# A change to a kernel

A Trainium2 kernel in raw Bass. Each change is traced through the code before it is run; then its result is given, and at the end why.

## The inputs

The reference program's inputs, by name, type and shape:

~~~text
x: float32 [32, 56, 128]
ctx_1024: float32 [32, 1500, 128]
L0_attn_w_qkv: float32 [128, 384]
L0_attn_proj_matrix: float32 [16, 8, 32]
L0_attn_w_out: float32 [128, 128]
L0_attn_b_out: float32 [128]
L0_xattn_Wq: float32 [128, 128]
L0_xattn_bq: float32 [128]
L0_xattn_Wk: float32 [128, 128]
L0_xattn_bk: float32 [128]
L0_xattn_Wv: float32 [128, 128]
L0_xattn_bv: float32 [128]
L0_xattn_Wo: float32 [128, 128]
L0_xattn_bo: float32 [128]
L0_ffn_W1: float32 [128, 512]
L0_ffn_b1: float32 [512]
L0_ffn_quantum_phases: float32 [512]
L0_ffn_quantum_weights_real: float32 [512]
L0_ffn_quantum_weights_imag: float32 [512]
L0_ffn_W2: float32 [512, 128]
L0_ffn_b2: float32 [128]
~~~

## The kernel

This version passes the check below. Parts that the changes do not touch are left out, as marked.

~~~python
from contextlib import ExitStack
import numpy as np
import concourse.bass as bass
from concourse import mybir
F32 = mybir.dt.float32
F16 = mybir.dt.float16
ALU = mybir.AluOpType
ACT = mybir.ActivationFunctionType
AX = mybir.AxisListType
P = 128
B, N, D = 32, 56, 128
S = 1500
# ... lines 13 to 16 left out
QUADS = B // 8
# ... lines 18 to 20 left out
HQ = H * N
KP = 125
KT = S // KP
KC = 3
CH = S // KC
MB = HQ // P
NM = MB * KC
# ... lines 28 to 30 left out
RING = 3
# ... lines 32 to 42 left out
for _name, _w in (("ident", P), ("wqT", P), ("wkT", P), ("wv", P), ("proj", H * FEAT), ("w_out", P),
# ... lines 44 to 46 left out
                  ("bk", 1), ("bv", 1), ("b1", 4), ("theta", 4), ("wr", 4), ("wi", 4)):
# ... lines 48 to 51 left out
def wait_past(engine, semaphore, count):
    if not isinstance(count, int) or count > 0:
        engine.wait_ge(semaphore, count)
def settle(engine, counter):
    engine.nop().then_inc(counter, 1)
STORE_ORDER = (0, 1, 3, 2)
END_SLOT = 2
X2T_STEPS = (2, 4, 6)
FBUF = 4
# ... lines 61 to 90 stand in the diff
    order = [("K", c) for c in range(KC)] + [("V", c) for c in range(KC)] + [("M", j) for j in range(NM)]
    return 2 + (order + [("X", 0)]).index((kind, i)) % 4
# ... lines 93 to 95 left out
        def w(name):
            at, width = PACK[name]
            return pack[:, at:at + width]
# ... lines 99 to 111 left out
def ln_stats(dve, src, stats, mv, sems, q):
    stats_done, var_ready, settled = sems
    for p in range(4):
        last = dve.bn_stats(stats[:, p, :], src[:, p * D:(p + 1) * D])
    last.then_inc(stats_done, 1)
    dve.wait_ge(stats_done, q + 1)
    settle(dve, settled)
    for p in range(4):
        last = dve.bn_aggr(mv[:, p, :], stats[:, p, :])
    last.then_inc(var_ready, 1)
def ln_apply(dve, src, dst, mv, std, rstd, std_ready, rstd_ready, q):
# ... lines 123 to 125 left out
    for p in range(4):
        last = dve.tensor_scalar(dst[:, p * D:(p + 1) * D], src[:, p * D:(p + 1) * D],
                                 mv[:, p, 0:1], rstd[:, p:p + 1], ALU.subtract, ALU.mult)
    return last
def decoder_block(nc, ctx_dram, x_dram, pack_dram, out_dram, m):
    pack, w, ident, eps, b2_all, wslots = (m[k] for k in ("pack", "w", "ident", "eps", "b2_all", "wslots"))
# ... lines 132 to 138 stand in the diff
        def sem(name):
            return stack.enter_context(nc.semaphore(name))
        wqp, wkp = sb("wqp", [P, H * FEAT]), sb("wkp", [P, H * FEAT])
        WkH, WkL = sb("WkH", [P, P], F16), sb("WkL", [P, P], F16)
        WvH, WvL = sb("WvH", [P, P], F16), sb("WvL", [P, P], F16)
# ... lines 144 to 161 left out
        qh = sb("qh", [P, B * SLOT], F16)
        ql = sb("ql", [P, B * SLOT], F16)
        q_stack = sb("q_stack", [96, G, B * SLOT], F16)
# ... lines 165 to 184 left out
        sp_settled, pool_settled, dve_settled = sem("sp_settled"), sem("pool_settled"), sem("dve_settled")
        mask_kv = w("maskKV").rearrange("p (e a c) -> p e a c", e=1, a=1).to_broadcast([P, 2, 8, 32])
# ... lines 187 to 193 stand in the diff
        v_ext = [sb(f"v_ext{i}", [P, KT, G, 48]) for i in range(2)]
        probs = sb("probs", [P, PBUF, HQ])
        mx = sb("mx", [P, NM])
        mrow = sb("mrow", [P, MB])
        m16, mT = sb("m16", [P, MB], F16), sb("mT", [MB, P], F16)
        ident16 = sb("ident16", [P, P], F16)
# ... lines 200 to 203 left out
        ready = {k: sem(f"unit_{k}") for k in "KVMXRY"}
        kh_done, kl_done, v_done, mx_done = sem("kh_done"), sem("kl_done"), sem("v_done"), sem("mx_done")
        m_fold, m_cast, m_ready, m_placed = sem("m_fold"), sem("m_cast"), sem("m_ready"), sem("m_placed")
        qd_ready, qm_ready, k_stacked = sem("qd_ready"), sem("qm_ready"), sem("k_stacked")
        s_ready, p_ready, pv_done = sem("s_ready"), sem("p_ready"), sem("pv_done")
        o_copied, r_inv, o_ready, y_added = sem("o_copied"), sem("r_inv"), sem("o_ready"), sem("y_added")
# ... lines 210 to 220 left out
        ln_stats_done, ln_var, ln_std, ln_rstd = ([sem(f"ln{k}_{what}") for k in (2, 3)]
# ... lines 222 to 228 left out
        UNITS = QUADS * G
        LAST = QUADS - 1
# ... lines 231 to 242 stand in the diff
                sp.dma_start(pack[:, 0:PACK_FIRST], pack_dram[:, 0:PACK_FIRST]).then_inc(pack_first, 16)
                sp.wait_ge(x_zeroed, 1)
                for e in range(2):
                    sp.dma_start(x_pairs[SLOT * e:SLOT * e + N, 0:4, :], x_view[e, :, 0:4, :]
                                 ).then_inc(x_first, 16)
                sp.dma_start(pack[:, PACK_FIRST:], pack_dram[:, PACK_FIRST:]).then_inc(pack_rest, 16)
                for e in range(2):
                    sp.dma_start(x_pairs[SLOT * e:SLOT * e + N, 4:, :], x_view[e, :, 4:, :]
                                 ).then_inc(x_rest, 16)
                def load(n, buf):
                    src = ctx_dram[bass.ds(n, 1), :, :].rearrange("o d s -> d (o s)")
                    sp.dma_start(c_in[:, buf, :], src).then_inc(c_loaded[buf], 16)
                load(0, 0)
                load(1, 1)
                def stack_q(q):
                    sp.wait_ge(ql_done, q + 1)
                    settle(sp, sp_settled)
                    wait_past(sp, q_stacked, q * 192)
                    if not isinstance(q, int):
                        settle(sp, sp_settled)
                    for c, part in enumerate((qh, ql, qh)):
                        for g in range(G):
                            sp.dma_start(q_stack[32 * c:32 * c + 32, g, bass.ds(q * QT, QT)],
                                         part[32 * g:32 * g + 32, bass.ds(q * QT, QT)]).then_inc(q_stacked, 16)
                stack_q(0)
                with sp.Fori(1, QUADS - 1) as q:
                    stack_q(q)
# ... lines 270 to 276 stand in the diff
                def place_m(n, u):
                    sp.wait_ge(m_ready, n + 1)
                    settle(sp, sp_settled)
                    sp.dma_start(q_diag[u][96:97, :].rearrange("o (r c) -> o r c", c=P), mT[:, :]).then_inc(m_placed, 16)
                sp.wait_ge(init, INIT)
                stack_k(0, 0)
                load(2, 0)
                sp.wait_ge(c_split, 2)
# ... lines 285 to 287 left out
                def body(b, u, stage2, load4):
                    if load4:
                        sp.wait_ge(c_split, b + 3)
                        settle(sp, sp_settled)
                        load(b + 4, u)
                    if stage2:
                        wait_past(sp, s_ready, b * KT)
                        settle(sp, sp_settled)
                        stack_k(b + 1, 1 - u)
                        place_m(b + 1, 1 - u)
                for b in range(2):
                    body(b, b, True, True)
                with sp.Fori(1, (B - 4) // 2) as i:
                    for u in range(2):
                        body(i * 2 + u, u, True, True)
                for b in range(B - 4, B):
                    body(b, b % 2, b + 1 < B, b + 4 < B)
                for count, q in enumerate(STORE_ORDER):
                    sp.wait_ge(out_ready, count + 1)
                    for e in range(2):
                        sp.dma_start(out_view[q, e, :, :, :],
                                     x_all[SLOT * e:SLOT * e + N, q, :].rearrange("r (p d) -> r p d", p=4)
                                     ).then_inc(stored, 16)
                sp.wait_ge(stored, QUADS * 32)
            @block.gpsimd
            def _(pool):
# ... lines 314 to 328 left out
                def add_b_out(q):
# ... lines 330 to 334 left out
                    nc.gpsimd.tensor_tensor(
                        xres[:, :].rearrange("p (a d) -> p a d", a=4), x_quad(q).rearrange("p (a d) -> p a d", a=4),
                        b_all[:, :].rearrange("p (o d) -> p o d", o=1).to_broadcast([P, 4, D]),
                        ALU.add).then_inc(xres_ready, 1)
# ... lines 339 to 344 left out
                def split(n, buf, half):
                    pool.wait_ge(c_loaded[buf], half * 16 + 16)
                    settle(pool, pool_settled)
                    nc.gpsimd.tensor_copy(c_hl[:, buf, 0, 0:S], c_in[:, buf, :]).then_inc(c_hi, 1)
                    pool.wait_ge(c_hi, n + 1)
                    nc.gpsimd.tensor_tensor(c_hl[:, buf, 1, 0:S], c_in[:, buf, :], c_hl[:, buf, 0, 0:S],
                                            ALU.subtract).then_inc(c_split, 1)
# ... lines 352 to 382 left out
                pool.wait_ge(ready["V"], KC)
                split(2, 0, 1)
                pool.wait_ge(q_stacked, 192 * QUADS)
                def body(b, pair, u, s1, s2, s3):
                    if s2:
                        wait_past(pool, s_ready, b * KT)
                        settle(pool, pool_settled)
                        diag_q(b + 1, 1 - u)
                    if s1:
                        pool.wait_ge(ready["M"], (b + 1) * NM)
                        settle(pool, pool_settled)
                        max_q(b + 2, u)
                    if s3:
                        pool.wait_ge(ready["V"], b * KC + 2 * KC)
                        split(b + 3, 1 - u, pair + 1 + u)
# ... lines 398 to 404 left out
                def add_b2(q):
                    pool.wait_ge(x2T_ps, q + 1)
                    xs = x_all[:, q, :].rearrange("p (a d) -> p a d", a=4)
                    nc.gpsimd.tensor_tensor(xs, xs, b2_all[:, :].rearrange("p (o d) -> p o d", o=1
                                                                           ).to_broadcast([P, 4, D]),
                                            ALU.add).then_inc(x2b_done, 1)
                for q in range(LAST):
                    add_b2(q)
                for k in range(UNITS):
                    pool.wait_ge(whole_ready, k + 1)
                    nc.gpsimd.tensor_tensor(turns[:, k % FBUF, :], turns[:, k % FBUF, :], whole[:, k % FBUF, :],
                                            ALU.subtract).then_inc(frac_ready, 1)
                add_b2(LAST)
            @block.scalar
            def _(act):
# ... lines 420 to 447 left out
                def denominators(q):
                    act.wait_ge(at_ps, q + 1)
                    nc.scalar.activation(den[:, :], banks[7], ACT.Identity, bias=eps_z[:, 0:1]).then_inc(den_done, 1)
# ... lines 451 to 456 left out
                def q_hi(q):
                    act.wait_ge(q_ps, q + 1)
                    nc.scalar.activation(qh[:, bass.ds(q * QT, QT)], banks[1], ACT.Identity,
                                         bias=w("bq")).then_inc(qh_done, 1)
                def exp(b, t):
                    act.wait_ge(s_ready, b * KT + t + 1)
                    wait_past(act, pv_done, b * KT + t - PBUF + 1)
                    nc.scalar.activation(probs[0:KP, t % PBUF, :].rearrange("p (a c) -> p a c", a=2),
                                         scores[t % 2][0:KP, :, 0:2 * GC], ACT.Exp, scale=SCALE).then_inc(p_ready, 1)
                def v_copy(n, i, u, bank):
                    act.wait_ge(ready["V"], n * 3 + i + 1)
                    nc.scalar.copy(v_ext[u][0:KP, 4 * i:4 * i + 4, :, 8:40],
                                   bank[0:KP, :].rearrange("p (t j c) -> p t j c", t=4, j=G)).then_inc(v_done, 1)
                def m_copy(n, bank):
# ... lines 471 to 482 stand in the diff
                with act.Fori(1, QUADS - 1) as q:
                    front(q, True, True)
# ... lines 485 to 494 stand in the diff
                act.wait_ge(turns_in, 1)
                nc.scalar.activation(ang[:, 3:5, :], ang[:, 1:3, :], ACT.Sin, scale=TWO_PI_BELOW).then_inc(sin_done, 1)
                root(QUADS - 1)
                x1_T(QUADS - 1)
# ... lines 499 to 519 stand in the diff
                                         bias=eps[:, 0:1]).then_inc(ln_std[k], 1)
                def x2_T(q):
# ... lines 522 to 528 stand in the diff
                body(B - 2, 0, False, True)
                root_f(0, 0, 4 * LAST, 1)
                body(B - 1, 1, False, False)
                def turn(k):
                    act.wait_ge(h_ps, k + 1)
                    nc.scalar.activation(turns[:, k % FBUF, :], banks[k % G], ACT.Identity,
# ... lines 535 to 537 left out
                for k in range(UNITS):
# ... lines 539 to 544 left out
                    if k == ROOT_UNIT:
                        root_f(0, 4 * LAST, 4 * QUADS, 2)
                    if k == ROOT_UNIT + 2:
                        x2_T(LAST)
                root_f(1, 0, 4 * LAST, LAST)
                root_f(1, 4 * LAST, 4 * QUADS, QUADS)
            @block.tensor
            def _(pe):
                pe.wait_ge(pack_first, 16)
                for i, name in enumerate(("wqT", "wkT")):
# ... lines 555 to 643 left out
                def unit(kind, i, n, u, bank, before):
                    if before is not None:
                        held, j, k = before
                        pe.wait_ge(DONE[held], k * PER[held] + j + 1)
                    if kind == "K":
                        if i == 0:
                            pe.wait_ge(c_split, n + 1)
                        for k, (wt, part) in enumerate(((WkH, 0), (WkH, 1), (WkL, 0))):
                            last = nc.tensor.matmul(bank[:, 0:CH], wt[:, :], c_hl[:, u, part, i * CH:(i + 1) * CH],
                                                    start=(k == 0), stop=(k == 2))
                    elif kind == "V":
                        for j in range(4):
                            at = (4 * i + j) * KP
# ... lines 657 to 669 stand in the diff
                    elif kind == "R":
                        pe.wait_ge(o_copied, n + 1)
                        nc.tensor.matmul(bank[:, 0:3 * N], w("selA"), o_sb[:, u, 0:3 * N], start=True, stop=True)
                        last = nc.tensor.matmul(bank[:, 3 * N:GC], w("selB"), o_sb[:, u, 3 * N:GC], start=True,
                                                stop=True)
                    else:
                        pe.wait_ge(o_ready, n * 2 + 2)
# ... lines 677 to 683 stand in the diff
                        pe.wait_ge(qd_ready, b + 1)
                        pe.wait_ge(m_placed, (b + 1) * 16)
                    wait_past(pe, p_ready, b * KT + t - 1)
# ... lines 687 to 691 left out
                def pv(b, t, u):
                    if t == 0:
                        pe.wait_ge(v_done, b * 3 + 3)
                        wait_past(pe, o_copied, b)
                    pe.wait_ge(p_ready, b * KT + t + 1)
                    for j in range(G):
                        at = j * GC
                        nc.tensor.matmul(O[32 * j:32 * j + 32, 0:3 * N], v_ext[u][0:KP, t, j, 0:32],
                                         probs[0:KP, t % PBUF, at:at + 3 * N], start=(t == 0), stop=(t == KT - 1),
                                         skip_group_check=True)
                    for j in range(G):
                        at = j * GC
                        last = nc.tensor.matmul(O[32 * j:32 * j + 16, 3 * N:GC], v_ext[u][0:KP, t, j, 32:48],
# ... lines 705 to 737 stand in the diff
                    for p in range(4):
                        last = nc.tensor.transpose(X2T_BANK[:, p * P:(p + 1) * P], x_all[:, q, p * D:(p + 1) * D],
                                                   ident)
                    last.then_inc(x2T_ps, 1)
                def hidden(k):
                    q, g = divmod(k, G)
# ... lines 744 to 748 left out
                def project(k):
                    q, g = divmod(k, G)
# ... lines 751 to 757 left out
                    if g == G - 1:
                        last.then_inc(f_ps, 1)
# ... lines 760 to 767 stand in the diff
                pe.wait_ge(pack_rest, 16)
                pe.wait_ge(split_done, 2)
# ... lines 770 to 772 left out
                early("K", 0, [0])
                queries(QUADS - 2)
                early("K", 0, range(1, KC))
                early("V", 0, range(KC))
                early("M", 0, range(0, 4))
                attend(QUADS - 1)
                early("M", 0, range(4, 8))
                out_projection(QUADS - 1)
                early("M", 0, range(8, 16))
                x1_T(QUADS - 1)
                early("M", 0, range(16, 19))
                queries(QUADS - 1)
                early("M", 0, range(19, NM))
                early("X", 0, [0])
                early("K1", 1, range(KC))
# ... lines 788 to 800 stand in the diff
                        unit("R", 0, B - 1, 1, ring[END_SLOT], None)
                        unit("Y", 0, B // 2 - 1, 0, ring[END_SLOT], None)
                    if k == ROOT_UNIT + 5:
                        x2_T(LAST)
# ... lines 805 to 809 left out
            def _(dve):
# ... lines 811 to 819 left out
                dve.memset(c_hl[:, :, :, S:S + 4], 0.0).then_inc(c_zeroed, 1)
                def feature(q, u):
# ... lines 822 to 827 left out
                    dve.scalar_tensor_tensor(dst, e_buf[:, u % 4, :], 1.0, relu_buf[:, u % 4, :], ALU.min,
                                             ALU.add).then_inc(feat_done, 1)
                def residual(q):
                    dve.wait_ge(yo_ps, q + 1)
                    dve.wait_ge(xres_ready, q + 1)
                    dve.tensor_tensor(xr[:, :], banks[1], xres[:, :], ALU.add).then_inc(xr_done, 1)
# ... lines 834 to 846 left out
                def q_lo(q):
                    dve.wait_ge(qh_done, q + 1)
                    dve.scalar_tensor_tensor(ql[:, bass.ds(q * QT, QT)], banks[1], w("bq"),
                                             qh[:, bass.ds(q * QT, QT)], ALU.add, ALU.subtract).then_inc(ql_done, 1)
# ... lines 851 to 877 left out
                for name, hi, lo in (("WkT", WkH, WkL), ("WvT", WvH, WvL)):
                    dve.tensor_tensor(lo[:, :], w(name), hi[:, :], ALU.subtract).then_inc(split_done, 1)
                for t in k_stack:
                    dve.memset(t[0:96, :, S:S + 4], 0.0).then_inc(init, 1)
                dve.memset(o_n[:, :, :, :], 0.0).then_inc(init, 1)
                steps = [0]
                def chain(ins):
                    ins.then_inc(c_step, 1)
                    steps[0] += 1
                    dve.wait_ge(c_step, steps[0])
# ... lines 888 to 890 left out
                chain(dve.tensor_scalar(n, n, ROUND, -ROUND, ALU.add, ALU.add))
                chain(dve.scalar_tensor_tensor(theta_r[:, :], n, -C1, theta, ALU.mult, ALU.add))
                chain(dve.scalar_tensor_tensor(theta_r[:, :], n, -C2, theta_r[:, :], ALU.mult, ALU.add))
                chain(dve.scalar_tensor_tensor(theta_r[:, :], n, -C3, theta_r[:, :], ALU.mult, ALU.add))
                chain(dve.tensor_scalar(f0, theta_r[:, :], INV2PI, None, ALU.mult))
                chain(dve.scalar_tensor_tensor(u_bias[:, :], w("b1"), 0.1 * INV2PI, f0, ALU.mult, ALU.add))
                chain(dve.tensor_scalar(f0, f0, 0.5, -0.5, ALU.min, ALU.max))
                chain(dve.tensor_scalar(f1, f0, 0.25, None, ALU.add))
                chain(dve.tensor_scalar(n, f1, ROUND, -ROUND, ALU.add, ALU.add))
                dve.tensor_tensor(f1, f1, n, ALU.subtract).then_inc(turns_in, 1)
                front(1, True)
# ... lines 902 to 918 stand in the diff
                                      ALU.max).then_inc(m_fold, 1)
                    dve.wait_ge(m_fold, n + 1)
                    wait_past(dve, ready["X"], n)
                    dve.tensor_scalar(m16[:, 0:MB], mrow[:, :], -1.0 / SHIFT, None, ALU.mult).then_inc(m_cast, 1)
                def invert(b, u, bank):
                    dve.wait_ge(ready["R"], b + 1)
                    dve.reciprocal(r_sb[:, u, :], bank[:, 0:GC]).then_inc(r_inv, 1)
                def scale_o(b, u):
                    dve.wait_ge(r_inv, b + 1)
                    dve.tensor_tensor(o_n[:, :, u, 0:N], o_sb[:, u, :].rearrange("p (s n) -> p s n", s=4),
                                      r_sb[:, u, :].rearrange("p (s n) -> p s n", s=4), ALU.mult).then_inc(o_ready, 1)
                def add_y(pair, bank):
                    dve.wait_ge(ready["Y"], pair + 1)
                    xs = x_pairs[:, bass.ds(pair, 1), :].rearrange("p o d -> p (o d)")
                    dve.tensor_tensor(xs, bank[:, 0:D], xs, ALU.add).then_inc(y_added, 1)
                def o_copy(b, u):
# ... lines 935 to 944 stand in the diff
                    m_max(0, i, banks[early_bank("M", i)])
                    if i == 3:
# ... lines 947 to 950 left out
                    if i == 12:
                        normalise(QUADS - 1)
# ... lines 953 to 959 stand in the diff
                chain(dve.tensor_tensor(ang[:, 5, :], ang[:, 5, :], ang[:, 6, :], ALU.add))
                chain(dve.scalar_tensor_tensor(s_coef[:, :], ang[:, 5, :], 0.1, w("wi"), ALU.mult, ALU.mult))
                def stats_of(k, pairs):
                    for a in pairs:
                        last = dve.bn_stats(stats_f[:, a, :], x_pairs[:, a, :])
                    last.then_inc(ln_stats_done[k], 1)
                def variances(k, pairs, count):
                    dve.wait_ge(ln_stats_done[k], count)
                    for a in pairs:
                        last = dve.bn_aggr(mv_f[:, k, a, :], stats_f[:, a, :])
                    last.then_inc(ln_var[k], 1)
                def invert_std(k, pairs, count):
                    dve.wait_ge(ln_std[k], count)
                    dve.reciprocal(rstd_f[:, k, pairs[0]:pairs[-1] + 1], std_f[:, k, pairs[0]:pairs[-1] + 1]
                                   ).then_inc(ln_rstd[k], 1)
                    dve.wait_ge(ln_rstd[k], count)
                def normalised(k, q):
                    for a in range(4 * q, 4 * q + 4):
                        last = dve.tensor_scalar(x_pairs[:, a, :], x_pairs[:, a, :], mv_f[:, k, a, 0:1],
                                                 rstd_f[:, k, a:a + 1], ALU.subtract, ALU.mult)
# ... lines 980 to 1013 stand in the diff
                body(B - 1, B // 2 - 1, 1, False, False, True)
                def rounded(k):
                    dve.wait_ge(turns_ready, k + 1)
                    wait_past(dve, frac_ready, k - FBUF + 1)
                    dve.tensor_scalar(whole[:, k % FBUF, :], turns[:, k % FBUF, :], ROUND, -ROUND, ALU.add,
                                      ALU.add).then_inc(whole_ready, 1)
                def modulated(k):
                    dve.wait_ge(sine_ready, k + 1)
                    dve.scalar_tensor_tensor(z[:, k % FBUF, :], sine[:, k % FBUF, :], s_coef[:, k % G:k % G + 1],
                                             banks[k % G], ALU.mult, ALU.add).then_inc(z_ready, 1)
                def relu(k):
# ... lines 1025 to 1027 left out
                    dve.tensor_scalar(hid[k // G % 2][:, k % G, :], z[:, k % FBUF, :], w("b1")[:, k % G:k % G + 1], 0.0,
                                      ALU.add, ALU.max).then_inc(hid_ready, 1)
                def sum3(q):
                    dve.wait_ge(f_ps, q + 1)
                    dve.wait_ge(x2b_done, q + 1)
                    dve.tensor_tensor(x_all[:, q, :], F_BANKS[q % 2], x_all[:, q, :], ALU.add).then_inc(y_done, 1)
                    dve.wait_ge(y_done, q + 1)
                    pairs = range(4 * q, 4 * q + 4)
# ... lines 1036 to 1041 stand in the diff
                scale_o(B - 1, 1)
                for k in range(UNITS):
                    modulated(k)
# ... lines 1045 to 1047 left out
                    if k == 0:
                        add_y(last_pair, ring[END_SLOT])
                    if k == 1:
                        dve.wait_ge(y_added, last_pair + 1)
                        stats_of(0, last_quad)
                        variances(0, last_quad, 2)
                    if k == ROOT_UNIT:
                        invert_std(0, last_quad, 2)
                        normalised(0, LAST).then_inc(x2_done, 1)
                    if k >= G + 2 and k % G == 2:
                        sum3(k // G - 1)
                invert_std(1, early, 1)
                normalised(1, 0).then_inc(out_ready, 1)
                sum3(LAST)
                normalised(1, 1).then_inc(out_ready, 1)
                invert_std(1, last_quad, 2)
                normalised(1, LAST).then_inc(out_ready, 1)
                normalised(1, 2).then_inc(out_ready, 1)
def pack_inputs(i):
    t = {name: np.zeros((P, width), np.float32) for name, (_, width) in PACK.items()}
    f = {k: np.asarray(v) for k, v in i.items()}
    part = np.arange(P)
    t["ident"][part, part] = 1
# ... lines 1071 to 1077 left out
    for h in range(H):
        j, s = divmod(h, 4)
        at = 32 * j + (8 + 8 * s if s < 3 else 0)
        t["WoSlots"][at:at + HD, s * P:(s + 1) * P] = f["L0_xattn_Wo"].T[h * HD:(h + 1) * HD]
    t["selA"][32 * (part // 32), part] = 1
    t["selB"][32 * (part // 32) + 8, part] = 1
    for h in range(4):
        t["maskKV"][32 * h:32 * h + 32, 8 * h:8 * h + 8] = 1
    for h in range(4):
        t["maskQ"][part % 32 // HD == h, h] = 1
    for h in range(H):
        t["maskM"][part // HD == h, h] = 1
    t["W1"][:] = f["L0_ffn_W1"]
    t["W2"][:] = f["L0_ffn_W2"].reshape(4, P, D).transpose(1, 0, 2).reshape(P, 4 * D)
    for name, key in (("bq", "L0_xattn_bq"), ("bk", "L0_xattn_bk"), ("bv", "L0_xattn_bv")):
        t[name][:, 0] = f[key]
    for name, key in (("b1", "L0_ffn_b1"), ("theta", "L0_ffn_quantum_phases"),
                      ("wr", "L0_ffn_quantum_weights_real"), ("wi", "L0_ffn_quantum_weights_imag")):
        t[name][:] = f[key].reshape(4, P).T
    for n, key in enumerate(("L0_attn_b_out", "L0_xattn_bo", "L0_ffn_b2")):
        t["rows"][0, n * P:(n + 1) * P] = f[key]
    return np.ascontiguousarray(np.concatenate([t[name] for name in PACK], axis=1))
# ... lines 1100 to 1106 stand in the diff
    out = nc.dram_tensor("out", (B, N, D), F32, kind="ExternalOutput").ap()
    build(nc, *drams, out)
    return run_bass_kernel_spmd(nc, [arrays], core_ids=[0]).results[0]["out"]
~~~

## The check

Each version is built for the chip and then run in the instruction-level simulator with its race detector on. The run must end, and the outputs must be finite and agree with the reference within bounds. A version can fail by a data race, a semaphore race, a deadlock, NaN or inf, wrong values, a read of memory that it has not written, or a refusal by the build. The simulator fills memory that was never written with NaN and refuses most reads of bytes that still belong to an earlier tile.

## Change 1, to the kernel above

~~~diff
--- before.py
+++ after.py
@@ -61,30 +61,46 @@
 PROJECT_LAG = 5
 AHEAD = 2
 ROOT_UNIT = 4
-M_COUNTS = (2, 2, 3, 2, 3, 2, 3, 2, 2)
-V_STEPS, Y_STEP = (0, 2, 4), 6
-X_STEP = 11
-TAIL = [("K", c) for c in range(KC)]
-def unit_plan(u):
-    steps = [[] for _ in range(KT)]
-    m = 0
-    for t, count in enumerate(M_COUNTS, start=1):
-        for _ in range(count):
-            steps[t].append(("M", m))
-            m += 1
-    for i, t in enumerate(V_STEPS):
-        steps[t].append(("V", i))
-    steps[X_STEP].append(("X", 0))
-    steps[0].insert(0, ("R", 0))
-    if u == 0:
-        steps[Y_STEP].insert(0, ("Y", 0))
+EARLY_M = 14
+U1_SHIFT = 1
+M_ORDER = [(r, c) for c in range(KC) for r in range(MB)]
+PLAN = ((("M1", "M1"), ()), (("V",), ("M1",)), (("R", "M1"), ("K",)), (("M1",), ("V",)),
+        (("M1",), ("K",)), (("M1",), ("V",)), (("K",), ("M2",)), (("M2",), ("X", "M2")),
+        (("Y", "M2"), ("M2", "M2")), (("M2", "M2"), ("M2",)), (("M2",), ("M2",)), (("M2", "M2"), ("M2",)))
+FIRST_COUNTS = (3, 3, 3, 3, 2)
+def unit_plan(u, first=False):
+    made = {"M1": 0 if first else EARLY_M}
+    steps = []
+    for t, parts in enumerate(PLAN):
+        step = []
+        for part in range(2):
+            kinds = list(parts[part])
+            if first and part == 0 and t < len(FIRST_COUNTS):
+                kinds += ["M1"] * FIRST_COUNTS[t]
+            units = []
+            for kind in kinds:
+                if kind == "Y" and u:
+                    continue
+                units.append((kind, made.get(kind, 0)))
+                made[kind] = made.get(kind, 0) + 1
+            step.append(units)
+        steps.append(step)
+    assert made["M1"] == NM and made["M2"] == EARLY_M and made["V"] == made["K"] == KC
     return steps
+def active(kind, s1, s2, before):
+    return {"K": s1, "M2": s1, "R": before, "Y": before}.get(kind, s2)
 def ring_slots():
-    rounds = [[unit for step in unit_plan(u) for unit in step] + TAIL for u in range(2)]
-    first, second = len(rounds[0]), len(rounds[1])
-    skip = -(first + second) % RING
-    return [{unit: k % RING for k, unit in enumerate(rounds[0])},
-            {unit: (first + k + (skip if unit in TAIL else 0)) % RING for k, unit in enumerate(rounds[1])}]
+    rounds = {}
+    for u, first in ((0, False), (1, False), (0, True)):
+        rounds[u, first] = [unit for step in unit_plan(u, first) for part in step for unit in part]
+    return {key: {unit: (k + key[0] * U1_SHIFT) % RING for k, unit in enumerate(units)}
+            for key, units in rounds.items()}
+def left_in_ring(slots, u, first, s1, s2, before):
+    left = {}
+    for (kind, i), slot in slots[u, first].items():
+        if active(kind, s1, s2, before):
+            left[slot] = (kind, i)
+    return left
 def early_bank(kind, i):
     if kind == "K1":
         return 4 + i
@@ -132,7 +148,7 @@
     x_all, psum, banks, u_bias, s_coef = (m[k] for k in ("x_all", "psum", "banks", "u_bias", "s_coef"))
     x_pairs = x_all[:, :, :].rearrange("p q (a d) -> p (q a) d", a=4)
     slots = ring_slots()
-    plans = [unit_plan(0), unit_plan(1)]
+    plans = {(u, first): unit_plan(u, first) for u, first in slots}
     with ExitStack() as stack:
         def sb(name, shape, dt=F32):
             return stack.enter_context(nc.sbuf_tensor(name, shape, dt))
@@ -187,7 +203,8 @@
         x_view = x_dram.rearrange("(a e) n d -> e n a d", e=2)
         c_in = sb("c_in", [P, 2, S])
         c_hl = sb("c_hl", [P, 2, 2, S + 4], F16)
-        kh, kl = sb("kh", [P, S], F16), sb("kl", [P, S], F16)
+        kh = [sb(f"kh{i}", [P, S], F16) for i in range(2)]
+        kl = [sb(f"kl{i}", [P, S], F16) for i in range(2)]
         k_stack = [sb(f"k_stack{i}", [P, G, S + 4], F16) for i in range(2)]
         q_diag = [sb(f"q_diag{i}", [P, HQ], F16) for i in range(2)]
         q_max = [sb(f"q_max{i}", [P, HQ], F16) for i in range(2)]
@@ -231,12 +248,12 @@
         W1, W2 = w("W1"), w("W2").rearrange("p (g n) -> p g n", g=G)
         out_view = out_dram.rearrange("(q p e) n d -> q e n p d", q=QUADS, e=2)
         X2T_BANK, F_BANKS = banks[5], (banks[4], banks[7])
-        assert 4 + slots[1]["R", 0] != 5
+        assert 4 + slots[1, False]["R", 0] != 5
         scores = [psum[:, 0:2, :], psum[:, 2:4, :]]
         ring = banks[4:7]
         O = banks[7]
-        PER = {"K": 3, "V": 3, "M": NM, "X": 1, "R": 1, "Y": 1}
-        DONE = {"K": kl_done, "V": v_done, "M": mx_done, "X": m_ready, "R": r_inv, "Y": y_added}
+        PER = {"K": KC, "V": KC, "M1": NM, "M2": NM, "X": 1, "R": 1, "Y": 1}
+        DONE = {"K": kl_done, "V": v_done, "M1": mx_done, "M2": mx_done, "X": m_ready, "R": r_inv, "Y": y_added}
         with nc.Block() as block:
             @block.sync
             def _(sp):
@@ -270,7 +287,9 @@
                 def stack_k(n, u):
                     sp.wait_ge(kl_done, (n + 1) * KC)
                     settle(sp, sp_settled)
-                    for c, part in enumerate((kh, kh, kl)):
+                    wait_past(sp, k_stacked, n * 192)
+                    settle(sp, sp_settled)
+                    for c, part in enumerate((kh[u], kh[u], kl[u])):
                         for g in range(G):
                             sp.dma_start(k_stack[u][32 * c:32 * c + 32, g, 0:S],
                                          part[32 * g:32 * g + 32, :]).then_inc(k_stacked, 16)
@@ -471,12 +490,12 @@
                     act.wait_ge(ready["X"], n + 1)
                     wait_past(act, m_placed, n * 16)
                     nc.scalar.copy(mT[:, :], bank.bitcast(F16)[0:MB, 0:P]).then_inc(m_ready, 1)
-                def k_hi(n, i, bank):
+                def k_hi(n, i, u, bank):
                     act.wait_ge(ready["K"], n * 3 + i + 1)
                     if i == 0:
-                        wait_past(act, ready["M"], n * NM)
-                        wait_past(act, k_stacked, n * 192)
-                    nc.scalar.activation(kh[:, i * CH:(i + 1) * CH], bank[:, 0:CH], ACT.Identity,
+                        wait_past(act, ready["M"], (n - 1) * NM)
+                        wait_past(act, k_stacked, (n - 1) * 192)
+                    nc.scalar.activation(kh[u][:, i * CH:(i + 1) * CH], bank[:, 0:CH], ACT.Identity,
                                          bias=w("bk")).then_inc(kh_done, 1)
                 x_T(0)
                 front(0, False, True)
@@ -485,10 +504,10 @@
                 front(QUADS - 1, True, False)
                 x1_T(QUADS - 2)
                 act.wait_ge(init, INIT)
-                k_hi(0, 0, banks[early_bank("K", 0)])
+                k_hi(0, 0, 0, banks[early_bank("K", 0)])
                 q_hi(QUADS - 2)
                 for i in range(1, KC):
-                    k_hi(0, i, banks[early_bank("K", i)])
+                    k_hi(0, i, 0, banks[early_bank("K", i)])
                 for i in range(KC):
                     v_copy(0, i, 0, banks[early_bank("V", i)])
                 denominators(QUADS - 1)
@@ -499,21 +518,21 @@
                 q_hi(QUADS - 1)
                 m_copy(0, banks[early_bank("X", 0)])
                 for i in range(KC):
-                    k_hi(1, i, banks[early_bank("K1", i)])
-                def body(b, u, s1, s2):
+                    k_hi(1, i, 1, banks[early_bank("K1", i)])
+                def body(b, u, s1, s2, first=False):
                     for t in range(KT):
                         exp(b, t)
-                        for kind, i in plans[u][t]:
+                        for kind, i in plans[u, first][t][0] + plans[u, first][t][1]:
+                            bank = ring[slots[u, first][kind, i]]
                             if kind == "V" and s2:
-                                v_copy(b + 1, i, 1 - u, ring[slots[u][kind, i]])
+                                v_copy(b + 1, i, 1 - u, bank)
                             if kind == "X" and s2:
-                                m_copy(b + 1, ring[slots[u][kind, i]])
+                                m_copy(b + 1, bank)
+                            if kind == "K" and s1:
+                                k_hi(b + 2, i, u, bank)
                         if not s2:
                             if t in X2T_STEPS:
                                 x2_T(X2T_STEPS.index(t))
-                    if s1:
-                        for i in range(3):
-                            k_hi(b + 2, i, ring[slots[u]["K", i]])
                 def root_f(k, lo, hi, count):
                     act.wait_ge(ln_var[k], count)
                     nc.scalar.activation(std_f[:, k, lo:hi], mv_f[:, k, lo:hi, 1], ACT.Sqrt,
@@ -522,7 +541,7 @@
                     act.wait_ge(x2T_ps, q + 1)
                     nc.scalar.copy(x2T[:, q, :], X2T_BANK).then_inc(x2T_sb, 1)
                 for b in range(2):
-                    body(b, b % 2, True, True)
+                    body(b, b % 2, True, True, b == 0)
                 with act.Fori(1, B // 2 - 1) as i:
                     for u in range(2):
                         body(i * 2 + u, u, True, True)
@@ -657,13 +676,14 @@
                             for k, (part, wt) in enumerate(((0, WvH), (1, WvH), (0, WvL))):
                                 last = nc.tensor.matmul(bank[:, j * P:(j + 1) * P], c_hl[:, u, part, at:at + P],
                                                         wt[:, :], start=(k == 0), stop=(k == 2))
-                    elif kind == "M":
-                        r, c = divmod(i, KC)
+                    elif kind in ("M1", "M2"):
+                        r, c = M_ORDER[i]
+                        if r == 0:
+                            pe.wait_ge(kh_done, n * KC + c + 1)
                         if i == 0:
-                            pe.wait_ge(kh_done, n * KC + KC)
                             pe.wait_ge(qm_ready, n + 1)
                         last = nc.tensor.matmul(bank[:, 0:CH], q_max[u][:, r * P:(r + 1) * P],
-                                                kh[:, c * CH:(c + 1) * CH], start=True, stop=True)
+                                                kh[u][:, c * CH:(c + 1) * CH], start=True, stop=True)
                     elif kind == "X":
                         pe.wait_ge(m_cast, n + 1)
                         last = nc.tensor.transpose(bank.bitcast(F16)[0:MB, 0:P], m16[:, :], ident16[:, :])
@@ -677,7 +697,7 @@
                         for s in range(4):
                             last = nc.tensor.matmul(bank[:, 0:D], o_n[:, s, :, :].rearrange("p e n -> p (e n)"),
                                                     wslots[:, s, :], start=(s == 0), stop=(s == 3))
-                    last.then_inc(ready[kind], 1)
+                    last.then_inc(ready[kind[0]], 1)
                 def score(b, t, u):
                     if t == 0:
                         pe.wait_ge(k_stacked, (b + 1) * 16 * 12)
@@ -705,33 +725,35 @@
                                                 probs[0:KP, t % PBUF, at + 3 * N:at + GC], start=False,
                                                 stop=(t == KT - 1), skip_group_check=True)
                     last.then_inc(pv_done, 1)
-                def body(b, pair, u, s1, s2, before):
-                    held = [("X", 0, b)] * RING
-                    for c in range(KC):
-                        if s2:
-                            held[slots[1 - u]["K", c]] = ("K", c, b + 1)
+                def of_batch(kind, b, pair):
+                    return {"K": b + 2, "M2": b + 2, "R": b - 1, "Y": pair - 1}.get(kind, b + 1)
+                def body(b, pair, u, s1, s2, before, held):
+                    first = not before
+                    held = dict(held)
                     def go(kind, i):
-                        n = {"K": b + 2, "R": b - 1, "Y": pair - 1}.get(kind, b + 1)
-                        if {"K": s1, "R": before, "Y": before}.get(kind, s2):
-                            slot = slots[u][kind, i]
-                            unit(kind, i, n, u if kind == "K" else 1 - u, ring[slot], held[slot])
+                        if active(kind, s1, s2, before):
+                            n, slot = of_batch(kind, b, pair), slots[u, first][kind, i]
+                            unit(kind, i, n, u if kind in ("K", "M2") else 1 - u, ring[slot], held[slot])
                             held[slot] = (kind, i, n)
                     lag = 1 if s2 else 3
                     for t in range(KT):
                         score(b, t, u)
                         if not s2 and t in X2T_STEPS:
                             x2_T(X2T_STEPS.index(t))
-                        half = (len(plans[u][t]) + 1) // 2
-                        for kind, i in plans[u][t][:half]:
+                        for kind, i in plans[u, first][t][0]:
                             go(kind, i)
+                        if t == 0 and before:
+                            pv(b - 1, KT - 1, 1 - u)
                         if t >= lag:
                             pv(b, t - lag, u)
-                        for kind, i in plans[u][t][half:]:
+                        for kind, i in plans[u, first][t][1]:
                             go(kind, i)
-                    for c in range(KC):
-                        go("K", c)
-                        if c < lag:
-                            pv(b, KT - lag + c, u)
+                    if not s2:
+                        for t in range(KT - lag, KT):
+                            pv(b, t, u)
+                def held_by(b, pair, u, s1, s2, before):
+                    left = left_in_ring(slots, u, not before, s1, s2, before)
+                    return {slot: (kind, i, of_batch(kind, b, pair)) for slot, (kind, i) in left.items()}
                 def x2_T(q):
                     pe.wait_ge(x2_done, q + 1)
                     wait_past(pe, x2T_sb, q)
@@ -760,8 +782,8 @@
                 def early(kind, n, units):
                     for i in units:
                         bank = early_bank(kind, i)
-                        unit(kind[0], i, n, n, banks[bank], held[bank])
-                        held[bank] = (kind[0], i, n)
+                        unit({"K1": "K", "M": "M1"}.get(kind, kind), i, n, n, banks[bank], held[bank])
+                        held[bank] = ({"K1": "K", "M": "M1"}.get(kind, kind), i, n)
                 held = [None] * 8
                 pe.wait_ge(init, INIT)
                 pe.wait_ge(c_zeroed, 1)
@@ -788,13 +810,14 @@
                 pe.wait_ge(ql_done, QUADS)
                 pe.wait_ge(row_done, 3)
                 pe.wait_ge(o_zeroed, 1)
-                for b in range(2):
-                    body(b, 0, b % 2, True, True, b > 0)
+                body(0, 0, 0, True, True, False, {s: held[4 + s] for s in range(RING)})
+                body(1, 0, 1, True, True, True, held_by(0, 0, 0, True, True, False))
                 with pe.Fori(1, B // 2 - 1) as i:
-                    for u in range(2):
-                        body(i * 2 + u, i, u, True, True, True)
-                for b in range(B - 2, B):
-                    body(b, b // 2, b % 2, b + 2 < B, b + 1 < B, True)
+                    body(i * 2, i, 0, True, True, True, held_by(i * 2 - 1, i - 1, 1, True, True, True))
+                    body(i * 2 + 1, i, 1, True, True, True, held_by(i * 2, i, 0, True, True, True))
+                last = B // 2 - 1
+                body(B - 2, last, 0, False, True, True, held_by(B - 3, last - 1, 1, True, True, True))
+                body(B - 1, last, 1, False, False, True, held_by(B - 2, last, 0, False, True, True))
                 pe.wait_ge(p_ready, B * KT)
                 for k in range(UNITS + PROJECT_LAG):
                     if k == G:
@@ -902,17 +925,19 @@
                 with dve.Fori(2, QUADS - 1) as q:
                     front(q, True)
                 front(QUADS - 1, True, True)
-                def k_lo(n, i, bank):
+                def k_lo(n, i, u, bank):
                     dve.wait_ge(kh_done, n * 3 + i + 1)
                     if i == 0:
-                        wait_past(dve, k_stacked, n * 192)
-                    dve.scalar_tensor_tensor(kl[:, i * CH:(i + 1) * CH], bank[:, 0:CH], w("bk"),
-                                             kh[:, i * CH:(i + 1) * CH], ALU.add, ALU.subtract).then_inc(kl_done, 1)
+                        wait_past(dve, k_stacked, (n - 1) * 192)
+                    dve.scalar_tensor_tensor(kl[u][:, i * CH:(i + 1) * CH], bank[:, 0:CH], w("bk"),
+                                             kh[u][:, i * CH:(i + 1) * CH], ALU.add, ALU.subtract).then_inc(kl_done, 1)
                 def m_max(n, i, bank):
                     dve.wait_ge(ready["M"], n * NM + i + 1)
                     if i == 0:
                         wait_past(dve, m_fold, n)
-                    dve.tensor_reduce(mx[:, i:i + 1], bank[:, 0:CH], AX.X, ALU.max).then_inc(mx_done, 1)
+                    r, c = M_ORDER[i]
+                    dve.tensor_reduce(mx[:, r * KC + c:r * KC + c + 1], bank[:, 0:CH], AX.X,
+                                      ALU.max).then_inc(mx_done, 1)
                 def m_row(n):
                     dve.wait_ge(mx_done, (n + 1) * NM)
                     dve.tensor_reduce(mrow[:, :], mx[:, :].rearrange("p (r c) -> p r c", c=KC), AX.X,
@@ -935,10 +960,10 @@
                     dve.wait_ge(pv_done, b * KT + KT)
                     dve.tensor_copy(o_sb[:, u, :], O[:, 0:GC]).then_inc(o_copied, 1)
                 normalise(QUADS - 2)
-                k_lo(0, 0, banks[early_bank("K", 0)])
+                k_lo(0, 0, 0, banks[early_bank("K", 0)])
                 q_lo(QUADS - 2)
                 for i in range(1, KC):
-                    k_lo(0, i, banks[early_bank("K", i)])
+                    k_lo(0, i, 0, banks[early_bank("K", i)])
                 dve.wait_ge(row_ps, 2)
                 dve.tensor_tensor(wslots[0:1, 0, :], banks[0][0:1, 0:P], m["bo_row"], ALU.add).then_inc(row_done, 1)
                 for i in range(NM):
@@ -953,7 +978,7 @@
                 m_row(0)
                 q_lo(QUADS - 1)
                 for i in range(KC):
-                    k_lo(1, i, banks[early_bank("K1", i)])
+                    k_lo(1, i, 1, banks[early_bank("K1", i)])
                 dve.wait_ge(sin_done, 1)
                 chain(dve.tensor_tensor(ang[:, 5, :], cs, w("wr"), ALU.mult))
                 chain(dve.tensor_tensor(ang[:, 6, :], sn, w("wi"), ALU.mult))
@@ -980,34 +1005,44 @@
                     return last
                 early = range(4 * LAST)
                 def body(b, pair, u, s1, s2, before):
+                    first = not before
+                    late = []
+                    def split_late():
+                        while late:
+                            i = late.pop()
+                            k_lo(b + 2, i, u, ring[slots[u, first]["K", i]])
                     for t in range(KT):
-                        for kind, i in plans[u][t]:
-                            if kind in "MRY":
-                                bank = ring[slots[u][kind, i]]
-                            if kind == "M" and s2:
-                                m_max(b + 1, i, bank)
-                                if i == NM - 1:
-                                    m_row(b + 1)
-                                    if not s1:
-                                        dve.wait_ge(y_added, 4 * LAST)
-                                        stats_of(0, early)
-                                        variances(0, early, 1)
-                            if kind == "R" and before:
-                                invert(b - 1, 1 - u, bank)
-                                scale_o(b - 1, 1 - u)
-                            if kind == "Y" and before:
-                                add_y(pair - 1, bank)
-                    for i in range(KC):
-                        if s1:
-                            k_lo(b + 2, i, ring[slots[u]["K", i]])
-                        if i == 0:
-                            o_copy(b, u)
+                        for part in range(2):
+                            for kind, i in plans[u, first][t][part]:
+                                bank = ring[slots[u, first][kind, i]]
+                                if kind == "M1" and s2:
+                                    m_max(b + 1, i, bank)
+                                    split_late()
+                                    if i == NM - 1:
+                                        m_row(b + 1)
+                                        if not s1:
+                                            dve.wait_ge(y_added, 4 * LAST)
+                                            stats_of(0, early)
+                                            variances(0, early, 1)
+                                if kind == "M2" and s1:
+                                    m_max(b + 2, i, bank)
+                                    split_late()
+                                if kind == "R" and before:
+                                    invert(b - 1, 1 - u, bank)
+                                    scale_o(b - 1, 1 - u)
+                                if kind == "Y" and before:
+                                    add_y(pair - 1, bank)
+                                if kind == "K" and s1:
+                                    late.append(i)
+                            if t == 0 and part == 0 and before and s2:
+                                o_copy(b - 1, 1 - u)
                 for b in range(2):
                     body(b, 0, b, True, True, b > 0)
                 with dve.Fori(1, B // 2 - 1) as i:
                     for u in range(2):
                         body(i * 2 + u, i, u, True, True, True)
                 body(B - 2, B // 2 - 1, 0, False, True, True)
+                o_copy(B - 2, 0)
                 invert_std(0, early, 1)
                 for q in range(LAST):
                     normalised(0, q).then_inc(x2_done, 1)
@@ -1036,6 +1071,7 @@
                     stats_of(1, pairs)
                     variances(1, pairs, q + 1)
                 last_pair, last_quad = B // 2 - 1, range(4 * LAST, 4 * QUADS)
+                o_copy(B - 1, 1)
                 for k in range(AHEAD):
                     rounded(k)
                 invert(B - 1, 1, ring[END_SLOT])
@@ -1100,7 +1136,7 @@
 def kernel(**inputs):
     import concourse.bacc as bacc
     from concourse.bass_utils import run_bass_kernel_spmd
-    nc = bacc.Bacc("TRN2", target_bir_lowering=False, num_devices=1)
+    nc = bacc.Bacc("TRN2", target_bir_lowering=False, num_devices=1, dynamic_dma_scratch_size=1024)
     arrays = {"ctx_in": np.ascontiguousarray(np.asarray(inputs["ctx_1024"]).transpose(0, 2, 1)), "x_in": np.ascontiguousarray(inputs["x"]),
               "pack_in": pack_inputs(inputs)}
     drams = [nc.dram_tensor(name, a.shape, F32, kind="ExternalInput").ap() for name, a in arrays.items()]
~~~

### Trace

**1. Hunks in order.**
- Plans: `PLAN`, `EARLY_M = 14`, `unit_plan(u, first)`, `active`, `ring_slots`, `left_in_ring`; these set ring slots (banks 4 to 6).
- `plans` becomes a dict.
- `kh`, `kl` become pairs.
- The assert gets `slots[1, False]`; `PER` and `DONE` get M1 and M2.
- `stack_k` waits on its own semaphore and reads `kh[u]`, `kl[u]`.
- ACT: `k_hi` waits for counts one batch lower; K moves inside the steps.
- PE: `M_ORDER`; the last `pv` of a batch moves to the next body; `held` is passed in.
- DVE: `k_lo`, the `mx` columns, a `late` list, `o_copy` moved.
- `dynamic_dma_scratch_size=1024`.

**2. Plan counts.** `HQ` = 16·56 = 896, MB = 7, KC = 3, NM = 21, KT = 12. M1 in `PLAN` is 2+1+1+1+1+1 = 7, and 14+7 = 21. With `first`, 3+3+3+3+2 = 14 more are added from 0, again 21. M2 over steps 6 to 11 is 1+2+3+3+2+3 = 14. V and K are three each. The asserts hold, and `PLAN` has 12 entries.

**3. Slots.** For u=0: M1 0,1; V 2; M1 3; R 4; M1 5; K 6; M1 7; V 8; M1 9; K 10; M1 11; V 12; K 13; M2 14,15; X 16; M2 17; Y 18; M2 19 to 29. That is 30 units, slot k%3. For u=1 there is no Y: 29 units, slot (k+1)%3. The first plan has 44 units and ends in slot 1, and body 1 also begins in slot 1. Does that overwrite an unread bank? `held_by` gives the last active unit per slot, here an M2 of batch 2, and `unit` waits `mx_done` ≥ 2·21+j+1. PE stalls until DVE has read the bank, and DVE's `m_max` needs nothing from body 1.

**4. `held` across the loop.** Trip i=1 takes `held_by(1, 0, 1, ...)`, a middle trip `held_by(i * 2 - 1, i - 1, 1, ...)`, and body 30 `held_by(29, 14, 1, ...)`: each is the body just before. Body 0 takes `held[4 + s]`, which are ("K", s, 1); the wait is `kl_done` ≥ 4+s, and `k_lo` itself follows `kh_done`, so both readers are finished.

**5. M order and counts.** Body b issues M1 14 to 20 of b+1, then M2 0 to 13 of b+2, so `ready["M"]` stays sorted by batch and `ready["M"], n * NM + i + 1` matches. At r=0 the unit waits `kh_done, n * KC + c + 1`; M1 at i=14 is (0, c=2) and waits for all three. M2 reaches c=1 only at i=7, in step 9, after K 1 in step 4. Operands: M2 takes index u, b+2 having parity u, and M1 takes 1-u. `mx` column `r * KC + c` suits `(r c)` in `m_row`.

**6. Is `mx` overwritten before the fold?** `m_max(b+2, 0)` waits `m_fold` ≥ b+2, and `m_row(b+1)` raises it to b+2 earlier in DVE order, at M1 20. Ordered, and no deadlock.

**7. Reuse of `kh[u]`.** `k_hi(b+2, 0)` overwrites batch b. Readers are M of b, `k_lo(b)` and the stacking DMAs. The waits are `ready["M"]` ≥ (b+1)·21 and `k_stacked` ≥ (b+1)·192. The second implies all of `stack_k(b)`, which itself waited `kl_done`, hence `k_lo(b)`. For n=0 and 1 the counts are not positive, and each buffer is then fresh. `k_lo` protects `kl[u]` by the same 192 count.

**8. `k_stacked` as one DMA semaphore.** The Trainium skill on DMA warns that two DMAs in flight on one semaphore can meet a wait early. Could batch n+1 fill batch n's count? `wait_past(sp, k_stacked, n * 192)` precedes each new set, so only one set is in flight and every waited count is a full multiple of it.

**9. The moved `pv(b - 1, KT - 1)`.** It reads `v_ext[1-u]`, which `v_copy(b+1, i, 1-u)` overwrites. `v_copy` waits `ready["V"]`, incremented by a V unit in step 1, issued after that `pv` in step 0. The Trainium skill on TensorE states that matmuls start and complete in program order, so the increment covers the read. Probs: `exp` still waits `b * KT + t - PBUF + 1`, whose count includes the moved call.

**10. Bank 7.** `pv(b, 0)` runs at t=1 and waits `o_copied` ≥ b. DVE does `o_copy(b-1)` after part 0 of step 0, waiting `pv_done` ≥ b·12. PE issues the two M1 units, then the last `pv`, before it stalls. No cycle. R in step 2 waits `o_copied` ≥ b. `o_sb[1-u]` was last read for batch b-3 by R and `scale_o`, a body earlier. Body 31 has s2 false, so `o_copy(B - 2, 0)` after body 30 replaces it; `pv(31, 0)` is at t=3. `o_copy(B - 1, 1)` follows body 31, whose tail issues `pv` 9 to 11.

**11. The `late` list.** K 6 shares slot 0 with unit 9; its `k_lo` comes after `m_max` of unit 7. K 10 is split after unit 11, and unit 13 needs it. K 13 is split after M2 14, and X 16 needs it. Each trigger is issued before the unit that waits, so DVE always reaches the split. The list is empty at body end.

**12. M2's inputs in time.** M2 0 of b+2 waits `qm_ready` ≥ b+3. `max_q(b+2, u)` in Pool's body b waits `ready["M"]` ≥ (b+1)·21, met in body b-1, or for b = 0 by the prologue's `early("M", 0, ...)` units. K of b+2 waits `c_split` ≥ b+3 from Pool's body b-1, which waits only V of b. Pool's prologue is left out; body 0's need for batch 1 is as in the old plan.

**13. Tail banks.** In body 30 the last active unit of slot 1 (bank 5) is X 16. `x2_T` writes bank 5 in body 31 from t=2, after `score(31, 0)` waited `m_placed` ≥ 32·16, which follows `m_copy`. R of body 31 is slot 2, bank 6, so the assert holds; it waits M1 20 of batch 31. R for B-1 has no `before`, but `o_copied` ≥ 32 follows `invert(B-2)` in DVE order.

**14. o_n and Y.** Y of pair-1 sits at t=8 in even bodies, after `scale_o(b-1)` at t=2. The next `scale_o` into `o_n` comes in the odd body, after DVE's `add_y` waited `ready["Y"]`. `y_added` ≥ 12 in body 30 is met by earlier bodies.

**15. Names and space.** `early` maps "K1" to "K" and "M" to "M1"; `ready[kind[0]]` covers M1 and M2. The PE `last` integer does not reach nested functions, which assign their own. SBUF grows by 2·3000 = 6000 bytes per partition; the total cannot be formed. The skill's SBUF page counts 16 KiB for descriptor scratch, which the argument cuts; no Pool-issued DMA is printed.

**16. Weighing.** No fault was found. The riskiest new access is `v_copy` into `v_ext[1-u]` while the previous batch's last `pv` is postponed, closed by `act.wait_ge(ready["V"], n * 3 + i + 1)` with PE's in-order completion. Next is overwriting `kh[u]`, closed by the two waits in `k_hi`. The remaining risk lies in left-out lines and space. The forecast is a pass.

Verdict before the run: it passes the check (chance of passing: 84 in 100).

### Result

The version passed the check. It also gave the right result on a Trainium2 chip.

## Why change 1 passed

A near version failed with a semaphore race:

~~~text
SemaphoreRace: PE (I-2224) waits for semaphore $170 k_stacked >= 384, which can be met by SP (I-244) (incremented it to 208), SP (I-245) (incremented it to 224), SP (I-246) (incremented it to 240), SP (I-247) (incremented it to 256), SP (I-248) (incremented it to 272), SP (I-249) (incremented it to 288), SP (I-250) (incremented it to 304), SP (I-251) (incremented it to 320), SP (I-252) (incremented it to 336), SP (I-253) (incremented it to 352), SP (I-254) (incremented it to 368), SP (I-255) (incremented it to 384) and also by SP (I-245) (incremented it to 224), SP (I-246) (incremented it to 240), SP (I-247) (incremented it to 256), SP (I-248) (incremented it to 272), SP (I-249) (incremented [cut]
~~~

From that version to this one:

~~~diff
--- before.py
+++ after.py
@@ -287,4 +287,6 @@
                 def stack_k(n, u):
                     sp.wait_ge(kl_done, (n + 1) * KC)
+                    settle(sp, sp_settled)
+                    wait_past(sp, k_stacked, n * 192)
                     settle(sp, sp_settled)
                     for c, part in enumerate((kh[u], kh[u], kl[u])):
~~~

The easiest place to break was the single DMA semaphore `k_stacked`. One `stack_k` issues 3·4 = 12 DMAs of 16, so 192 per batch, and `score(b, 0)` waits `(b + 1) * 16 * 12`; for b = 1 that is 384.

Before the change, `k_hi` and `k_lo` of batch n waited `k_stacked` ≥ n·192 because `kh` and `kl` were single. So `kl_done` ≥ (n+1)·KC implied that all earlier sets had landed. With paired buffers both wait only `(n - 1) * 192`. `kl_done` for batch 2 then proves set 0 alone, and SP can issue set 2 while set 1 is in flight.

The near version has just that. PE's wait for 384 can be met by I-244 to I-255, or by a set without I-244. The printed list is cut; the missing 16 likely comes from batch 2's first DMA.

`wait_past(sp, k_stacked, n * 192)` restores the order on SP: for n = 2 it waits 384, so set 2 starts only after set 1. The rule, that an intermediate total of two DMAs in flight on one semaphore does not tell which has landed, stands in the skill's DMA page; the message shows the checker applying it.

The trace in hindsight. The forecast was right. Step 8 decided it, quoting the line that the near version lacks, though step 16 ranks `v_ext` and `kh[u]` as riskiest instead.

False steps:
- Step 5, "Body b issues M1 14 to 20 of b+1": body 0 issues M1 0 to 20 of batch 1, and body 30 issues no M2.
- Step 10, "a body earlier": `o_sb[1-u]` holding batch b-3 was read in body b-2, two before body b.
- Step 12, "waits only V of b": `split` also waits `c_loaded[buf]` and `c_hi`, behind Pool's `s_ready` and `ready["M"]` waits. For b = 0 there is no body b-1: that split is the prologue's `split(2, 0, 1)`, which is printed.

Steps 12 and 15 rested on left-out Pool lines and an unformed space total; the pass settles both for the build and simulator, and the reported chip run was right.

To carry over. When a buffer is doubled and its reuse waits drop by one batch, check whether those waits also kept successive DMA sets on one shared semaphore apart, and find the line that now does.
